# A change to a kernel

A Trainium2 kernel in raw Bass. Each change is traced through the code before it is run; then its result is given, and at the end why.

## The inputs

From the reference program:

~~~python
kernel_name = 'mk_perceiver_d1_seqx_r2_65d88d'
~~~

The reference program's inputs, by name, type and shape:

~~~text
x: float32 [1, 512, 512]
ctx_1024: float32 [1, 8192, 512]
L0_xattn_Wq: float32 [512, 1024]
L0_xattn_bq: float32 [1024]
L0_xattn_Wk: float32 [512, 1024]
L0_xattn_bk: float32 [1024]
L0_xattn_Wv: float32 [512, 1024]
L0_xattn_bv: float32 [1024]
L0_xattn_Wo: float32 [1024, 512]
L0_xattn_bo: float32 [512]
L0_attn_norm1_w: float32 [512]
L0_attn_norm2_w: float32 [512]
L0_attn_in_proj_w: float32 [2048, 512]
L0_attn_conv_w: float32 [1024, 1, 4]
L0_attn_conv_b: float32 [1024]
L0_attn_x_proj_w: float32 [64, 1024]
L0_attn_dt_proj_w: float32 [1024, 32]
L0_attn_dt_proj_b: float32 [1024]
L0_attn_A_log: float32 [1024, 16]
L0_attn_D: float32 [1024]
L0_attn_out_proj_w: float32 [512, 1024]
L0_attn_w1: float32 [2048, 512]
L0_attn_w3: float32 [2048, 512]
L0_attn_w2: float32 [512, 2048]
L0_ffn_router_w: float32 [16, 512]
L0_ffn_gate_up_w: float32 [16, 512, 1024]
L0_ffn_down_w: float32 [16, 512, 512]
L0_ffn_shared_gate_w: float32 [1024, 512]
L0_ffn_shared_up_w: float32 [1024, 512]
L0_ffn_shared_down_w: float32 [512, 1024]
~~~

## The kernel

This version passes the check below. Parts that the changes do not touch are left out, as marked.

~~~python
import math
import numpy as np
import concourse.bass as bass
from concourse import mybir
from contextlib import ExitStack
F32 = mybir.dt.float32
F16 = mybir.dt.float16
ALU = mybir.AluOpType
ACT = mybir.ActivationFunctionType
AX = mybir.AxisListType
P = 128
T = 512
D = 512
TT = T // P
# ... lines 15 to 17 left out
class Chain:
    def __init__(self, eng, sem):
        self.eng, self.sem, self.n = eng, sem, 0
# ... lines 21 to 23 left out
    def wait(self):
        self.eng.wait_ge(self.sem, self.n)
# ... lines 26 to 36 left out
    def sb(self, name, shape, dt=F32):
        return self.ctx.enter_context(self.nc.sbuf_tensor(f"{self.prefix}_{name}", shape, dt))
    def ps(self, name, shape, dt=F32):
        return self.ctx.enter_context(self.nc.psum_tensor(f"{self.prefix}_{name}", shape, dt))
    def sem(self, name):
        self.sems.append(self.nc.alloc_semaphore(f"{self.prefix}_{name}"))
        return self.sems[-1]
# ... lines 44 to 48 left out
NH = 16
DH = 64
S = 8192
CK = 512
NCK = S // CK
PAIRS = NH // 2
KT = S // P
WC = 2048
TW = 3
WT = TW * (NCK // 2 - 1)
def latent_queries(nc, keep, x, wq, bq, wk, wv, bk, ctxT, q_dram):
    with ExitStack() as ctx:
        m = Space(nc, ctx, "lq")
        N = NH * DH
# ... lines 63 to 68 left out
        bqc, bqs = m.sb("bqc", [P, PAIRS]), m.sb("bqs", [P, PAIRS])
        qf = m.sb("qf", [P, 4, T])
        qh, ql = keep.qh, [(keep.ch if j < 4 else keep.cl)[1][:, j % 4, :] for j in range(PAIRS)]
# ... lines 72 to 83 left out
        halves = [(w, slice(h * N // 2, (h + 1) * N // 2)) for w in range(3) for h in range(2)]
# ... lines 85 to 87 left out
        def _(sp):
            def load_context(n, sem):
                sp.dma_start(keep.cf[n][:, :, :], ctxT.rearrange("(c p) s -> p c s", p=P)[:, :, n * CK:(n + 1) * CK]
# ... lines 91 to 93 left out
            for n, (w, cols) in enumerate(halves):
# ... lines 95 to 98 left out
                src = (wq, wk, wv)[w].rearrange("(c p) n -> p c n", p=P)
                sp.dma_start(wf[n % 3][:, :, :], src[:, :, cols]).then_inc(w_in[n % 3], 16)
# ... lines 101 to 104 left out
            for js, low in ((slice(0, 4), keep.ch[1]), (slice(4, 8), keep.cl[1])):
                sp.wait_ge(ql_ready, js.stop)
                for s, q in enumerate((qh[:, js, :], low[:, :, :])):
                    sp.dma_start(q_dram[s].rearrange("(j p) t -> p j t", p=P)[:, js, :], q).then_inc(keep.q_out, 16)
# ... lines 109 to 113 left out
        def _(act):
            def split(n):
                w, cols = halves[n]
                act.wait_ge(w_in[n % 3], 16 * (n // 3 + 1))
                nc.scalar.activation(his[w][:, :, cols], wf[n % 3][:, :, :], ACT.Copy, scale=SW).then_inc(wh_ready, 1)
# ... lines 119 to 121 left out
            for c in range(DC):
                act.wait_ge(xT_ready, c + 1)
                nc.scalar.activation(xh[:, c, :], xT[:, c, :], ACT.Copy, scale=SA).then_inc(xh_ready, 1)
            split(1)
            act.wait_ge(c_in, 16)
            nc.scalar.activation(keep.ch[0][:, :, :], keep.cf[0][:, :, :], ACT.Copy, scale=SA).then_inc(ch_ready, 1)
            split(2)
            act.wait_ge(b_ready, 1)
            for j in range(PAIRS):
# ... lines 131 to 136 left out
                nc.scalar.activation(qh[:, j, :], qf[:, j % 4, :], ACT.Copy).then_inc(qh_ready, 1)
# ... lines 138 to 140 left out
        def _(dve):
            own = Chain(dve, own_dve)
            def split(n):
                w, cols = halves[n]
                dve.wait_ge(wh_ready, n + 1)
                nc.vector.scalar_tensor_tensor(los[w][:, :, cols], wf[n % 3][:, :, :], SW, his[w][:, :, cols],
# ... lines 147 to 165 left out
            for j in range(PAIRS):
                dve.wait_ge(qh_ready, j + 1)
                nc.vector.tensor_tensor(ql[j], qf[:, j % 4, :], qh[:, j, :],
# ... lines 169 to 172 left out
        def _(pe):
# ... lines 174 to 177 left out
            for j in range(PAIRS):
# ... lines 179 to 182 left out
                cols = slice(j * P, (j + 1) * P)
                product(nc, qp[:, j % 4, :], [p for c in range(DC) for p in
                                              three(wh[:, c, cols], wl[:, c, cols], xh[:, c, :], xl[:, c, :])]
                        ).then_inc(q_ready, 1)
LOG_P_MAX = math.log(256.0)
# ... lines 188 to 194 stand in the diff
        kf, vf = m.sb("kf", [P, 4, CK]), m.sb("vf", [P, 4, CK])
        ksh, ksl = ([m.sb(f"{n}{i}", [P, PAIRS, CK], F16) for i in range(2)] for n in ("ksh", "ksl"))
        vs = [m.sb(f"vs{i}", [P, NH, CK // P, 2 * DH], F16) for i in range(2)]
        tf = [m.sb(f"tf{i}", [P, WC]) for i in range(TW)]
# ... lines 199 to 205 stand in the diff
        t_in = [m.sem(f"t_in{i}") for i in range(TW)]
        t_out = [m.sem(f"t_out{i}") for i in range(TW)]
        th_ready, ts_ready, cs_ready = m.sem("th_ready"), m.sem("ts_ready"), m.sem("cs_ready")
        made = m.sem("made")
        c_in = [m.sem(f"c_in{i}") for i in range(2)]
        ch_ready, cl_ready = m.sem("ch_ready"), m.sem("cl_ready")
        k_ready, s1_ready = m.sem("k_ready"), m.sem("s1_ready")
        kf_ready, kl_ready, vl_ready, s1_max = m.sem("kf_ready"), m.sem("kl_ready"), m.sem("vl_ready"), m.sem("s1_max")
        tl_ready, v_ready = m.sem("tl_ready"), m.sem("v_ready")
# ... lines 215 to 222 stand in the diff
            return range(3 * burst, min(3 * burst + 3, PAIRS * TT))
        ctx_v = ctxT.rearrange("(c p) s -> p c s", p=P)
        def chunks(eng, chunk):
            chunk(0, 0, 0, None, {})
            with eng.Fori(0, NCK // 2 - 1) as i:
                for odd in (1, 0):
                    chunk(i * 2 + (2 - odd), odd, i + (1 - odd), i, {2: 0, 6: 1} if odd else {4: 2})
            chunk(NCK - 1, 1, NCK // 2 - 1, None, {})
        @block.sync
        def _(sp):
            def load_weights(i, e):
                sp.dma_start(tf[e][:, :], wpack[bass.ds(i * TW + e, 1), :, :]
                             .rearrange("o p n -> (o p) n")).then_inc(t_in[e], 16)
            def store_weights(i, e, more):
                sp.wait_ge(tl_ready, i * TW + e + 1)
                for s, t in enumerate((th, tl)):
                    sp.dma_start(wsplit[s].rearrange("p w n -> p (w n)")[:, bass.ds(i * (TW * WC) + e * WC, WC)],
# ... lines 240 to 242 left out
            def chunk(g, par, i, tiles, more):
                if more or g in (0, NCK - 3):
                    sp.wait_ge(ch_ready, g + 1)
                    sp.wait_ge(cl_ready, g + 1)
# ... lines 247 to 262 stand in the diff
                load_weights(0, e)
            chunk(0, 0, None, (), True)
            with sp.Fori(0, NCK // 2 - 2) as i:
                chunk(i * 2 + 1, 1, i, (0, 1), True)
                chunk(i * 2 + 2, 0, i, (2,), True)
            last = NCK // 2 - 2
# ... lines 269 to 282 stand in the diff
                nxt = 1 - par
                for n in range(8):
                    after = n == 1 and (i is not None or g == 0)
                    if after:
                        pool.wait_ge(cs_ready, g + 1)
                    e = tiles.get(n - 1)
                    if e is not None:
                        pool.wait_ge(ts_ready, i * TW + e + 1)
                    pool.wait_ge(kh_ready, PAIRS * g + n + 1)
                    nc.gpsimd.tensor_tensor(ksl[par][:, n, :], kf[:, n % 4, :], ksh[par][:, n, :],
                                            ALU.subtract).then_inc(kl_ready, 1)
                    pool.wait_ge(vh_ready, VT * g + n + 1)
                    kt, hs = n // 2, slice(n % 2 * 8, n % 2 * 8 + 8)
                    nc.gpsimd.tensor_tensor(vs[par][:, hs, kt, DH:2 * DH],
                                            vf[:, n % 4, :].rearrange("p (h d) -> p h d", d=DH),
                                            vs[par][:, hs, kt, 0:DH], ALU.subtract).then_inc(vl_ready, 1)
# ... lines 299 to 307 left out
        def _(act):
            def chunk(g, par, uses, i, tiles):
                act.wait_ge(k_out[par], 64 * (uses + 1))
                act.wait_ge(v_out[par], 16 * (uses + 1))
                for n in range(8):
                    act.wait_ge(k_ready, PAIRS * g + n + 1)
                    act.wait_ge(kl_ready, PAIRS * g + n + 1)
                    nc.scalar.activation(kf[:, n % 4, :], kp[:, :], ACT.Identity,
                                         bias=bks[:, n:n + 1], scale=1.0 / SW).then_inc(kf_ready, 1)
                    act.wait_ge(kf_ready, PAIRS * g + n + 1 + 2)
                    nc.scalar.activation(ksh[par][:, n, :], kf[:, n % 4, :], ACT.Copy).then_inc(kh_ready, 1)
                    act.wait_ge(v_ready, VT * g + n + 2)
                    kt, half = n // 2, n % 2
                    act.wait_ge(vl_ready, VT * g + n + 1)
                    nc.scalar.activation(vf[:, n % 4, :], vp[:, :], ACT.Copy, scale=1.0 / SW).then_inc(vf_ready, 1)
                    act.wait_ge(vf_ready, VT * g + n + 1 + 2)
                    nc.scalar.activation(
                        vs[par][:, half * 8:(half + 1) * 8, kt, 0:DH],
                        vf[:, n % 4, :].rearrange("p (h d) -> p h d", d=DH), ACT.Copy).then_inc(vh_ready, 1)
                    if n == 0 and (i is not None or g == 0):
                        nxt = 1 - par
                        if i is None:
                            act.wait_ge(keep.q_out, 64)
                        act.wait_ge(c_in[nxt], 16 * (uses + 1) + 16 * par)
                        nc.scalar.activation(ch[nxt][:, :, :], cf[nxt][:, :, :], ACT.Copy,
                                             scale=SA).then_inc(ch_ready, 1)
                        act.wait_ge(ch_ready, g + 2)
                        nc.scalar.activation(cf[nxt][:, :, :], cf[nxt][:, :, :], ACT.Copy,
                                             scale=SA).then_inc(cs_ready, 1)
                    if n in tiles:
                        e = tiles[n]
                        act.wait_ge(t_in[e], 16 * (i + 1))
                        act.wait_ge(t_out[e], 32 * (i + 1))
                        nc.scalar.activation(th[e][:, :], tf[e][:, :], ACT.Copy, scale=SW).then_inc(th_ready, 1)
                        act.wait_ge(th_ready, i * TW + e + 1)
# ... lines 343 to 349 stand in the diff
            dve.sem_inc(cl_ready, 1)
            dve.sem_inc(kf_ready, 2)
            dve.sem_inc(kl_ready, 4)
            dve.sem_inc(vl_ready, 4)
            dve.sem_inc(s1_max, 2)
            dve.sem_inc(v_ready, 1)
            dve.sem_inc(vf_ready, 2)
            for par in range(2):
                dve.sem_inc(k_out[par], 64)
                dve.sem_inc(v_out[par], 16)
                dve.sem_inc(c_in[par], 16)
            for e in range(TW):
                dve.sem_inc(t_out[e], 32)
            def maxima(g, tiles):
                for m in tiles:
                    if isinstance(g, int) and g == 0 and m < TT:
                        continue
                    dve.wait_ge(s1_ready, g * (PAIRS * TT * 2) + (m - TT + 1) * 2)
                    nc.vector.reduce_max(mx[:, bass.ds(g * (NH * TT) + 2 * (m - TT), 2)], s1[:, m % 3, :, :],
                                         AX.X).then_inc(s1_max, 1)
            def chunk(g, par, uses, i, tiles):
                for n in range(8):
# ... lines 372 to 381 stand in the diff
                                    LOG_P_MAX / SCORE / ONE_K, ALU.mult, ALU.add).then_inc(negm_ready, 1)
        @block.tensor
        def _(pe):
            def scores(g, par, tiles):
                for m in tiles:
                    if isinstance(g, int) and g == 0 and m < TT:
                        continue
                    j, t = (m // TT - 1) % PAIRS, m % TT
                    keys = ksh[par if m >= TT else 1 - par]
                    for e in range(2):
                        rows = slice(e * DH, (e + 1) * DH)
                        nc.tensor.matmul(s1[:, m % 3, e, :], keep.qh[rows, j, t * P:(t + 1) * P],
                                         keys[rows, j, :], start=True, stop=True,
                                         tile_position=(rows.start, 0)).then_inc(s1_ready, 1)
            def scores_free(g, tiles):
                if isinstance(g, int) and g == 0 and tiles[-1] < TT:
                    return
                pe.wait_ge(kh_ready, PAIRS * g + tiles[-1] // TT)
                pe.wait_ge(s1_max, g * (PAIRS * TT) + tiles[0] - TT + 2)
            def chunk(g, par, uses, i, tiles):
                def units(at, bank, pairs, done):
                    for k in range(12):
                        if at + k + 1 in BURSTS:
                            scores_free(g, tiles_of(BURSTS.index(at + k + 1)))
# ... lines 406 to 408 left out
                        if at + k + 1 in BURSTS:
                            scores(g, par, tiles_of(BURSTS.index(at + k + 1)))
                pe.wait_ge(ch_ready, g + 1)
                pe.wait_ge(cl_ready, g + 1)
                for n in range(8):
                    pe.wait_ge(kf_ready, PAIRS * g + n + 2)
                    cols = slice(n * P, (n + 1) * P)
                    units(24 * n, kp[:, :], [p for c in range(DC) for p in three(
                        keep.wkh[:, c, cols], keep.wkl[:, c, cols], ch[par][:, c, :], cl[par][:, c, :])], k_ready)
                    pe.wait_ge(vf_ready, VT * g + n + 2)
                    kt, half = n // 2, n % 2
                    tok, cols = slice(kt * P, (kt + 1) * P), slice(half * 512, (half + 1) * 512)
# ... lines 421 to 429 stand in the diff
RING = 8
FULL = 4
SUMS_AT, SCALE_AT, HIGH_AT, LOW_AT, CUT = 8, 14, 16, 18, 20
EPS1, EPS2 = 1e-5, 1e-6
LAG = 1
HP = KT // 2
SP = 4
HS = HP // SP
NST = 3
NQ = 4
# ... lines 440 to 446 stand in the diff
        k_cur = m.sb("k_cur", [P, S], F16)
        k_one = m.sb("k_one", [P, S], F16)
        vs = m.sb("vs", [P, KT, P], F16)
        ones = m.sb("ones", [P, 32], F16)
# ... lines 451 to 455 left out
        bvc, bvs, nw, nws = (m.sb(n, [P, k]) for n, k in (("bvc", PAIRS), ("bvs", PAIRS), ("nw", DC), ("nws", DC)))
# ... lines 457 to 467 left out
        ql_zero, none_ready, none_out = m.sem("ql_zero"), m.sem("none_ready"), m.sem("none_out")
        q_in, q_rest_in, const_ready = m.sem("q_in"), m.sem("q_rest_in"), m.sem("const_ready")
        k_in = [m.sem(f"k_in{i}") for i in range(NQ)]
        v_in = [m.sem(f"v_in{i}") for i in range(NQ)]
# ... lines 472 to 475 left out
        s_ready, oh_ready, ol_ready, y_ready = m.sem("s_ready"), m.sem("oh_ready"), m.sem("ol_ready"), m.sem("y_ready")
        w_in, next_in, made = m.sem("w_in"), m.sem("next_in"), m.sem("made")
        var_ready, sd_ready, h_ready = m.sem("var_ready"), m.sem("sd_ready"), m.sem("h_ready")
        hT_ready, hh_ready, hl_ready = m.sem("hT_ready"), m.sem("hh_ready"), m.sem("hl_ready")
# ... lines 480 to 492 stand in the diff
                    sp.dma_start(k[at:at + DH, cols],
                                 kd[s].rearrange("d h n -> d (h n)")[:, bass.ds(n * S + q * QK, QK)]).then_inc(k_in[q], 16)
            def load_values(n, q):
# ... lines 496 to 511 stand in the diff
                         none[:, :].unsqueeze(1).to_broadcast([P, SLOTS, 2 * D])).then_inc(none_out, 16)
            def load_next(h):
                for q in range(NQ):
                    sp.wait_ge(st_ready, h * HP + QP * (q + 1))
                    load_keys(h + 1, q)
                    sp.wait_ge(pv_done, h * HP + QP * (q + 1) + RING)
                    load_values(h + 1, q)
            def store(j, e):
                h = 2 * j + e
                sp.wait_ge(acc_read, 2 * h + 4)
                sp.dma_start(sums[:, bass.ds(h * T, T)],
                             parts[0:P:32, 1, :]).then_inc(o_out, 16)
                for n, a in enumerate((a0, a1)):
                    sp.dma_start(a[e * DH:(e + 1) * DH, :], parts[n * DH:(n + 1) * DH, 0, :]).then_inc(o_out, 16)
            def factors(j):
                sp.wait_ge(o_out, j * 96 + 144)
                sp.dma_start(dn, sums.rearrange("n (j p c) -> j p n c", p=P, c=8)[bass.ds(j, 1)]
                             .rearrange("o p n c -> p (o n) c")).then_inc(dn_in, 16)
                sp.wait_ge(r_ready, j + 1)
                sp.dma_start(r_dram.rearrange("(j p c) -> j p c", p=P, c=8)[bass.ds(j, 1)]
                             .rearrange("o p c -> p (o c)"), dn[:, 0, :]).then_inc(r_out, 16)
                sp.wait_ge(r_out, j * 16 + 16)
                for e in range(2):
                    sp.dma_start(rb[e * DH:(e + 1) * DH, :],
                                 r_dram[bass.ds(j * (2 * T) + e * T, T)].partition_broadcast(DH)).then_inc(rb_in, 16)
            with sp.Fori(0, PAIRS - 1) as j:
# ... lines 538 to 541 left out
            load_next(NH - 2)
            store(PAIRS - 1, 0)
            sp.wait_ge(st_ready, (NH - 1) * HP + 2 * QP)
            load_split(sp, wsplit, W.O, k_cur[:, 0:2 * WC], k_one[:, 0:2 * WC], w_in)
            store(PAIRS - 1, 1)
            factors(PAIRS - 1)
            sp.wait_ge(pl_ready, NH * HP + RING)
            sp.dma_start(xs, x.rearrange("(t p) d -> p t d", p=P)).then_inc(small_in, 16)
            sp.wait_ge(st_ready, NH * HP)
            load_split(sp, wsplit, W.IN, keep.big[2][:, :], keep.big[3][:, :], next_in)
            sp.wait_ge(none_out, 16)
            sp.wait_ge(next_in, 32)
        @block.gpsimd
# ... lines 555 to 562 stand in the diff
            identity(nc, pool, ident, made)
        def turns(eng, step, steps, cut, end=None):
            for s in range(cut):
                step(0, s)
            with eng.Fori(0, NH - 1) as h:
                for s in range(cut, steps + cut):
                    step(h, s)
                if end:
                    end(h)
            for s in range(cut, steps):
                step(NH - 1, s)
            if end:
                end(NH - 1)
        def pair_turns(eng, step, end, late, once):
# ... lines 577 to 579 left out
            with eng.Fori(0, PAIRS - 1) as j:
                for e in range(2):
                    for s in range(CUT, HP + CUT):
                        step(2 * j + e, s)
                        if s == HP + 2:
                            end(2 * j + e)
                        if e and s - HP in late:
                            late[s - HP](j)
            for s in range(CUT, HP + CUT):
                step(NH - 2, s)
                if s == HP + 2:
                    end(NH - 2)
            for s in range(CUT, HP):
                step(NH - 1, s)
            end(NH - 1)
        @block.scalar
        def _(act):
            def hi(h, s):
                g = h * HP + s
                act.wait_ge(pf_ready, g + 1)
                act.wait_ge(pv_done, g + 1)
                nc.scalar.activation(ph[:, s % RING, :, :], pf[:, s % FULL, :, :], ACT.Copy).then_inc(ph_ready, 1)
            def pair(h, s):
                g = h * HP + s
                act.wait_ge(st_ready, g + 1)
                act.wait_ge(pl_ready, g + 1 + RING - FULL)
                nc.scalar.activation(pf[:, s % FULL, :, :], st[:, s % HP % NST, :, :], ACT.Exp,
                                     scale=SCORE).then_inc(pf_ready, 1)
                if s and (s - 1) % 8 not in DVE_HI:
                    hi(h, s - 1)
            def high(j):
# ... lines 611 to 616 stand in the diff
            nc.scalar.activation(both[1][:, :, :], both[0][:, :, :], ACT.Sqrt).then_inc(sd_ready, 1)
            for c in range(DC):
                act.wait_ge(hT_ready, c + 1)
                nc.scalar.activation(keep.hh[:, c, :], hT[c], ACT.Copy, scale=nws[:, c:c + 1]).then_inc(hh_ready, 1)
# ... lines 621 to 627 stand in the diff
            dve.sem_inc(o_out, 48)
            def scaled():
                dve.wait_ge(vec_in, 32)
                nc.vector.tensor_scalar(bvs[:, :], bvc[:, :], SA, None, ALU.mult).then_inc(consts, 1)
                nc.vector.tensor_scalar(nws[:, :], nw[:, :], SA, None, ALU.mult).then_inc(consts, 1)
                dve.wait_ge(consts, 2)
            def pair(h, s):
                g = h * HP + s
                if s % 8 in DVE_HI:
# ... lines 637 to 639 left out
                    dve.wait_ge(ph_own, h * (HP - act_highs(HP)) + s + 1 - act_highs(s + 1))
                else:
                    dve.wait_ge(ph_ready, h * act_highs(HP) + act_highs(s + 1))
                nc.vector.tensor_tensor(pl[:, s % RING, :, :], pf[:, s % FULL, :, :], ph[:, s % RING, :, :],
                                        ALU.subtract).then_inc(pl_ready, 1)
            def end(h):
                dve.wait_ge(pv_done, h * HP + HP + RING)
# ... lines 647 to 660 left out
            def low(j):
                dve.wait_ge(oh_ready, j + 1)
                nc.vector.scalar_tensor_tensor(ol[:, bass.ds(j, 1), :].rearrange("p o t -> p (o t)"), a0,
                                               bvs[:, bass.ds(j, 1)], oh[:, bass.ds(j, 1), :].rearrange("p o t -> p (o t)"),
                                               ALU.add, ALU.subtract).then_inc(ol_ready, 1)
            pair_turns(dve, pair, end, {SUMS_AT: reciprocals, SCALE_AT: scale, LOW_AT: low}, scaled)
            reciprocals(PAIRS - 1)
            scale(PAIRS - 1)
            low(PAIRS - 1)
            own.n = 4 * PAIRS
# ... lines 671 to 703 left out
        def _(pe):
            def values(h, d):
                step = range(SP * d, SP * (d + 1))
                for s in step:
                    if s % QP == 0:
                        pe.wait_ge(v_in[s // QP], 16 * (h + 1))
                    pe.wait_ge(pl_ready, h * HP + s + 1 + RING)
                    if s == 0:
                        pe.wait_ge(acc_read, h * 2 + 1)
                    for e in range(2):
                        nc.tensor.matmul(acc[:, 0, :], vs[:, 2 * s + e, :], ph[:, s % RING, e, :],
                                         start=(s == 0 and e == 0), stop=False)
                for s in step:
                    for e in range(2):
                        for c in range(2):
                            to = slice(e * DH + c * 32, e * DH + (c + 1) * 32)
                            nc.tensor.matmul(acc[to, 0, :], vs[:, 2 * s + e, c * 32:(c + 1) * 32],
                                             pl[:, s % RING, e, :], start=False, stop=(s == HP - 1),
                                             tile_position=(0, to.start))
                for s in step:
                    if s == 0:
                        pe.wait_ge(acc_read, h * 2 + 2)
                    for n, (p, half) in enumerate((p, half) for p in (ph, pl) for half in range(2)):
                        last = nc.tensor.matmul(acc[n * 32:(n + 1) * 32, 1, :], ones[:, :], p[:, s % RING, half, :],
                                                start=(s == 0), stop=(s == HP - 1), tile_position=(0, n * 32))
                    last.then_inc(pv_done, 1)
# ... lines 730 to 739 stand in the diff
                elif not isinstance(g, int) or g >= NST:
                    pe.wait_ge(pf_ready, g - NST + 1)
                q = bass.ds((h + ahead) * T, T)
                for e in range(2):
                    tile = slice((2 * w + e) * P, (2 * w + e + 1) * P)
                    nc.tensor.matmul(st[:, w % NST, e, :], k_cur[:, tile], qh[:, q], start=True, stop=False)
                    last = nc.tensor.matmul(st[:, w % NST, e, :], k_one[:, tile], ql[:, q], start=False, stop=True)
                last.then_inc(st_ready, 1)
            def step(h, d):
                ahead, w = divmod(d, HS)
                for s in range(SP * w, SP * (w + 1)):
                    scores(h, ahead, s)
                if d >= LAG:
                    values(h, d - LAG)
            pe.wait_ge(q_in, 64)
            turns(pe, step, HS, LAG)
            for d in range(HS - LAG, HS):
                values(NH - 1, d)
            pe.wait_ge(pf_ready, NH * HP)
            pe.wait_ge(w_in, 32)
            for j in range(PAIRS):
                pe.wait_ge(ol_ready, j + 1)
                for t in range(TT):
                    tok = slice(t * P, (t + 1) * P)
                    last = product(nc, yp[t], three(oh[:, j, tok], ol[:, j, tok], woh[:, j, :], wol[:, j, :]),
                                   start=(j == 0), stop=(j == PAIRS - 1))
                    if j == PAIRS - 1:
                        last.then_inc(y_ready, 1)
            pe.wait_ge(made, 2)
            pe.wait_ge(acc_read, 2 * NH + 2)
# ... lines 770 to 782 left out
def load_split(eng, wsplit, where, hi, lo, sem):
    at, n = where
    for s, t in enumerate((hi, lo)):
        eng.dma_start(t, wsplit[s][:, at:at + n, :].rearrange("p w n -> p (w n)")).then_inc(sem, 16)
UNSCALE = 1.0 / (SA * SW)
def row_factor(nc, dve, own, src, st, mv, var, sd, rs, tmp, var_ready, sd_ready, n, eps, rms, rows_in=None):
    for t in range(TT):
        if rows_in:
            dve.wait_ge(rows_in[t], 16)
        own.inc(nc.vector.bn_stats(st[:, t, :], src[:, t, :]))
# ... lines 793 to 814 left out
def transpose_rows(nc, src, dst, ident, ready):
    for c in range(DC):
        for t in range(TT):
            last = nc.tensor.transpose(dst[:, c, t * P:(t + 1) * P], src[:, t, c * P:(c + 1) * P], ident[:, :])
        last.then_inc(ready, 1)
def product(nc, out, pairs, start=True, stop=True):
    for n, (a, b) in enumerate(pairs):
# ... lines 822 to 826 left out
DIC = DI // P
DS = 16
DR = 32
# ... lines 830 to 832 left out
def scan_rows(keep, first):
    return [keep.big[first + q // 4][:, q % 4 * WC:(q % 4 + 1) * WC].bitcast(F32)
            .rearrange("p (n t) -> p n t", t=T) for q in range(PASSES)]
def mamba_inputs(nc, keep, convw, convb, dtb, xd_dram, wsplit):
    with ExitStack() as ctx:
# ... lines 838 to 845 left out
        ds = m.sb("ds", [3 * DR, T], F16)
# ... lines 847 to 857 left out
        halves = (slice(0, DIC // 2), slice(DIC // 2, DIC))
# ... lines 859 to 863 left out
        def _(sp):
# ... lines 865 to 867 left out
            load_split(sp, wsplit, W.SMALL, sh[:, :], sl[:, :], small_in)
            for n, s in enumerate((0, 1, 0)):
                at = DIC * 64 + 64
                sp.dma_start(dtw[n * DR:(n + 1) * DR, :], wsplit[s][0:DR, W.SMALL[0], at:at + DI]).then_inc(dtw_in, 16)
# ... lines 872 to 874 left out
            for q, dst in enumerate(scan_rows(keep, 0)):
# ... lines 876 to 881 left out
        def _(act):
            def conv_out(c):
# ... lines 884 to 888 left out
                nc.scalar.activation(xih[:, c, :], keep.xin[:, c, :], ACT.Copy, scale=SA).then_inc(xih_ready, 1)
            after = {c + 1 + c // 2: c for c in range(DIC)}
            for f in range(2 * DIC):
                if f == LAST:
                    act.wait_ge(xd_ready, 1)
                    nc.scalar.activation(xd[:, :], xdp[:, :], ACT.Copy, scale=UNSCALE).then_inc(xd_read, 1)
                    act.wait_ge(xd_read, 1)
                    for n in range(2):
                        nc.scalar.activation(ds[n * DR:(n + 1) * DR, :], xd[0:DR, :], ACT.Copy, scale=SA).then_inc(dh_ready, 1)
# ... lines 898 to 904 left out
                    for n, half in enumerate(halves):
# ... lines 906 to 908 left out
                if f < DIC:
                    nc.scalar.activation(xp[:, f, 3:], zp[:, f % 4, :], ACT.Copy, scale=UNSCALE).then_inc(p_read, 1)
# ... lines 911 to 949 left out
        def _(pe):
# ... lines 951 to 956 left out
            for f in range(2 * DIC):
# ... lines 958 to 968 left out
                cols = slice(f * P, (f + 1) * P)
# ... lines 970 to 977 left out
def mamba_scan(nc, keep, a_log, dskip, xd_dram, wsplit):
    with ExitStack() as ctx:
        m = Space(nc, ctx, "ms")
        bb, cc = (scan_rows(keep, first) for first in (0, 2))
# ... lines 982 to 993 left out
        tiles = [op[:, t, :] for t in range(TT - 1)] + [hs[:, 0, 0, :]]
# ... lines 995 to 1008 left out
        def wait_states(eng, i):
            if i % PASSES in POOL_OUT:
                eng.wait_ge(scanned, i + 1)
            else:
                eng.wait_ge(dve_hc, i + 1 - pool_passes(i))
        def wait_outputs(eng, i):
            if i % PASSES in POOL_OUT:
                eng.wait_ge(pool_hc, pool_passes(i + 1))
            else:
                eng.wait_ge(dve_hc, i + 1 - pool_passes(i))
# ... lines 1019 to 1060 left out
        def _(act):
            def high(f):
                act.wait_ge(y_ready, f + 1)
                nc.scalar.activation(keep.yh[:, f, :], y[:, f % 2, :], ACT.Copy).then_inc(yh_ready, 1)
# ... lines 1065 to 1149 left out
def load_gates(eng, keep, wsplit, cols, sem):
    for n, at in enumerate((W.W1[0], W.W3[0])):
        for s in range(2):
            eng.dma_start(keep.big[2 * n + s].rearrange("p (c n) -> p c n", c=DC)[:, :, cols],
                          wsplit[s][:, at:at + DC, cols]).then_inc(sem, 16)
def second_norm(nc, keep, n2w, wsplit):
    with ExitStack() as ctx:
# ... lines 1157 to 1175 left out
        def _(act):
# ... lines 1177 to 1179 left out
            for c in range(DC):
                act.wait_ge(hT_ready, c + 1)
                nc.scalar.activation(keep.hh[:, c, :], hT[:, c, :], ACT.Copy, scale=nws[:, c:c + 1]).then_inc(hh_ready, 1)
# ... lines 1183 to 1202 left out
EH = 512
# ... lines 1204 to 1211 left out
def gated_mlp(nc, keep, wsplit, gate_up, down):
    with ExitStack() as ctx:
# ... lines 1214 to 1237 left out
        def _(act):
            for f in range(DFC):
# ... lines 1240 to 1243 left out
                if f:
                    act.wait_ge(mf_ready, f)
                    nc.scalar.activation(mh[:, f - 1, :], mf[:, (f - 1) % 2, :], ACT.Copy).then_inc(mh_ready, 1)
            act.wait_ge(mf_ready, DFC)
            nc.scalar.activation(mh[:, DFC - 1, :], mf[:, (DFC - 1) % 2, :], ACT.Copy).then_inc(mh_ready, 1)
            act.wait_ge(next_in, 32)
            nc.scalar.activation(ex.gh[0], ex.gf[0], ACT.Copy, scale=SW).then_inc(next_h, 1)
# ... lines 1251 to 1284 left out
        def _(pe):
            for f in range(DFC):
                cols = slice(f * P, (f + 1) * P)
# ... lines 1288 to 1311 left out
def experts(nc, keep, xs_dram, ys_dram, wsplit, gate_up, down, out):
    with ExitStack() as ctx:
# ... lines 1314 to 1321 left out
        ident16, before, ones = (m.sb(n, [P, P], F16) for n in ("ident16", "before", "ones"))
        shape = [P, TT, NE]
        lg, rank, eq, one, two, sig, row, below = (
            m.sb(n, shape) for n in ("lg", "rank", "eq", "one", "two", "sig", "row", "below"))
        mask = m.sb("mask", shape, F16)
        top, first = m.sb("top", [P, TT]), m.sb("first", [P, TT])
# ... lines 1328 to 1331 left out
        number, done, whose = m.sb("number", [P, OVER]), m.sb("done", [P, OVER, NE]), m.sb("whose", [P, OVER])
# ... lines 1333 to 1346 left out
        count = op[:, 1, 0:NE]
# ... lines 1348 to 1374 left out
        def _(sp):
            at = DIC * 64
            for s, r in enumerate((rh, rl)):
                sp.dma_start(r.rearrange("p c n -> p (c n)"), wsplit[s][:, W.SMALL[0], at:at + DC * NE]).then_inc(w_in, 16)
# ... lines 1379 to 1400 left out
            def load_rows(s):
# ... lines 1402 to 1405 left out
                sp.dma_start(xr[s % 2][:, :], xs_dram[own_slot(s), :]).then_inc(x_in[s % 2], 16)
# ... lines 1407 to 1433 left out
        def _(pool):
# ... lines 1435 to 1456 left out
            for par in range(2):
                pool.wait_ge(y_out[par], 16 * ((SLOTS + 1 - par) // 2))
            for t in range(TT):
                for k, place in enumerate((place1, place2)):
                    nc.gpsimd.indirect_dma_start(
                        out=yg[:, t, k, :], out_offset=None, in_=ys_dram,
                        in_offset=bass.IndirectOffsetOnAxis(ap=place[:, t:t + 1], axis=0)).then_inc(fetched[t], 16)
        @block.scalar
        def _(act):
            def split_down(w, p):
                cs = slice(2 * p, 2 * p + 2)
                nc.scalar.activation(dh[w % 2][:, cs, :], df[w % 3][:, cs, :], ACT.Copy, scale=SW).then_inc(dh_ready, 1)
            def split_gates(w, cs):
                par = w % 2
                if cs[0] == 0:
                    act.wait_ge(g_in[w % 3], 16 * arrivals(w))
                for c in cs:
                    nc.scalar.activation(gh[par][:, c, :], gf[w % 3][:, c, :], ACT.Copy, scale=SW).then_inc(gh_ready, 1)
            def down_in(w):
                act.wait_ge(d_in[w % 3], 16 * arrivals(w))
            def high(h, j):
                act.wait_ge(mf_ready, h * EHC + j + 1 + 2)
                nc.scalar.activation(mh[:, j, :], mf[:, j, :], ACT.Copy).then_inc(mh_ready, 1)
# ... lines 1480 to 1495 left out
            def rows(s):
                act.wait_ge(sx_ready, s + 1)
                nc.scalar.activation(xt[s % 2][:, :, :], sxt, ACT.Copy).then_inc(xt_ready, 1)
            def high_slot(s):
                act.wait_ge(smt_ready, s + 1)
                nc.scalar.activation(smh[:, :, :], smt, ACT.Copy).then_inc(smh_ready, 1)
            def result(s):
# ... lines 1503 to 1505 left out
                nc.scalar.activation(yc[s % 2][:, :], op[:, s % TT, :], ACT.Copy, scale=UNSCALE).then_inc(yc_ready, 1)
# ... lines 1507 to 1523 left out
            for c in range(DC):
                act.wait_ge(hT_ready, c + 1)
                nc.scalar.activation(keep.hh[:, c, :], op[:, c, :], ACT.Copy, scale=SA).then_inc(hh_ready, 1)
            nc.scalar.activation(ah[:, :, 0, :], keep.a[:, :, :], ACT.Copy, scale=SA).then_inc(ah_ready, 1)
# ... lines 1528 to 1537 left out
        def _(dve):
# ... lines 1539 to 1543 left out
            def split_down(w, p):
                cs, par = slice(2 * p, 2 * p + 2), w % 2
# ... lines 1546 to 1548 left out
            def split_gates(w, cs):
                par = w % 2
# ... lines 1551 to 1587 left out
            def places():
# ... lines 1589 to 1611 left out
                own.done(nc.vector.reduce_sum(whose[:, :], done[:, :, :], AX.X))
                nc.vector.tensor_scalar(expert[:, :], whose[:, :], float(NE - 1), None, ALU.min).then_inc(expert_ready, 1)
            def chosen_rows(ts):
                for t in ts:
                    dve.wait_ge(fetched[t], 16 * TOP)
                    for k, g in enumerate((g1, g2)):
# ... lines 1618 to 1676 left out
        def _(pe):
# ... lines 1678 to 1684 left out
            def down_shared(h):
                w = h * (SETS - 1)
                pe.wait_ge(dl_ready, w * 2 + 2)
                for t in range(TT):
                    tok = slice(t * P, (t + 1) * P)
# ... lines 1690 to 1700 left out
            def shared(h):
                w = h * (SETS - 1)
                pe.wait_ge(gl_ready, w * DC + DC)
                for j in range(EHC):
                    for half, bank, free, ready in ((0, gp, sg_ready, g_ready), (1, up, mf_ready, u_ready)):
                        cols = slice(half * EH + j * P, half * EH + (j + 1) * P)
# ... lines 1707 to 1717 left out
                        product(nc, bank[:, j % 2, :], [p for c in range(DC) for p in
                                                        three(gh[w % 2][:, c, cols], gl[w % 2][:, c, cols],
# ... lines 1720 to 1738 left out
            def project(s, half, bank):
                w, x = s + 1, xt[s % 2]
                cols = slice(half * EH, (half + 1) * EH)
                for c in range(DC):
                    if half == 0:
                        pe.wait_ge(gl_ready, w * DC + c + 1)
                    last = product(nc, bank, three(x[:, c, :], x[:, DC + c, :], gh[w % 2][:, c, cols],
                                                   gl[w % 2][:, c, cols]), start=(c == 0), stop=(c == DC - 1))
# ... lines 1747 to 1787 left out
            for t in range(TT):
                tok = slice(t * P, (t + 1) * P)
# ... lines 1790 to 1802 left out
def program(nc, x, ctxT, wq, bq, wk, bk, wv, bv, bo, n1w, n2w, convw, convb, dtb, a_log, dskip, wpack, gate_up,
            down, out):
    def scratch(name, shape, dt=F32):
        return nc.dram_tensor(name, shape, dt).ap()
    q_dram = scratch("q_dram", [2, NH * DH, T], F16)
    kd = scratch("kd", [2, DH, NH, S], F16)
# ... lines 1809 to 1820 stand in the diff
        keep.wkh, keep.wkl, keep.wvh, keep.wvl = (m.sb(n, [P, DC, NH * DH], F16) for n in ("wkh", "wkl", "wvh", "wvl"))
        keep.qh = m.sb("qh", [P, PAIRS, T], F16)
        keep.cf = [m.sb(f"cf{i}", [P, DC, CK]) for i in range(2)]
        keep.ch, keep.cl = ([m.sb(f"{n}{i}", [P, DC, CK], F16) for i in range(2)] for n in ("ch", "cl"))
# ... lines 1825 to 1831 stand in the diff
        keep.big = [m.sb(f"big{i}", [P, 4 * WC], F16) for i in range(4)]
# ... lines 1833 to 1839 stand in the diff
            keep.yh, keep.yl = (m.sb(n, [P, DIC, T], F16) for n in ("yh", "yl"))
            mamba_inputs(nc, keep, convw, convb, dtb, xd_dram, wsplit)
            with ExitStack() as output:
                keep.outl = Space(nc, output, "output").sb("outl", [P, DIC, D], F16)
                mamba_scan(nc, keep, a_log, dskip, xd_dram, wsplit)
                second_norm(nc, keep, n2w, wsplit)
        gated_mlp(nc, keep, wsplit, gate_up, down)
        experts(nc, keep, xs_dram, ys_dram, wsplit, gate_up, down, out)
# ... lines 1848 to 1850 left out
def layout(inputs):
# ... lines 1852 to 1867 left out
    out = dict(
        x=a["x"][0], ctxT=a["ctx_1024"][0].T, wq=g("Wq"), bq=columns(g("bq")), wk=g("Wk"), bk=columns(g("bk")),
        wv=g("Wv"), bv=columns(g("bv")), bo=g("bo"), n1w=columns(b("norm1_w")), n2w=columns(b("norm2_w")),
        convw=b("conv_w").reshape(DIC, P, 4).transpose(1, 0, 2), convb=columns(b("conv_b")),
        dtb=columns(b("dt_proj_b")), a_log=b("A_log").reshape(DIC, P, DS).transpose(1, 0, 2), dskip=columns(b("D")),
        wpack=packed.reshape(P, WT, WC).transpose(1, 0, 2), gate_up=gate_up, down=down)
# ... lines 1874 to 1885 left out
~~~

## The check

Each version is built for the chip and then run in the instruction-level simulator with its race detector on. The run must end, and the outputs must be finite and agree with the reference within bounds. A version can fail by a data race, a semaphore race, a deadlock, NaN or inf, wrong values, a read of memory that it has not written, or a refusal by the build. The simulator fills memory that was never written with NaN and refuses most reads of bytes that still belong to an earlier tile.

## Change 1, to the kernel above

~~~diff
--- before.py
+++ after.py
@@ -188,7 +188,7 @@
 ONE_K = 256.0
 SCORE = 1.0 / (SA * SA * 8)
 BURSTS = (18, 36, 54, 71, 88, 105, 122, 139, 156, 173, 190)
-def context_keys_values(nc, keep, ctxT, kd, vd, m_dram, wpack, wsplit):
+def context_keys_values(nc, keep, ctxT, kd, vd, mrow, wpack, wsplit):
     with ExitStack() as ctx:
         m = Space(nc, ctx, "kv")
         cf, ch, cl, bks = keep.cf, keep.ch, keep.cl, keep.bks
@@ -199,7 +199,6 @@
         th, tl = ([m.sb(f"{n}{i}", [P, WC], F16) for i in range(TW)] for n in ("th", "tl"))
         mx = m.sb("mx", [P, NCK * NH * TT])
         mr, negm = m.sb("mr", [P, NH * TT]), m.sb("negm", [P, NH * TT])
-        mrow = m.sb("mrow", [NH * TT, P], F16)
         ident = m.sb("ident", [P, P])
         kp, vp = m.ps("kp", [P, CK]), m.ps("vp", [P, CK])
         s1 = m.ps("s1", [P, 3, 2, CK])
@@ -215,8 +214,8 @@
         kh_ready, vh_ready, vf_ready = m.sem("kh_ready"), m.sem("vh_ready"), m.sem("vf_ready")
         k_out = [m.sem(f"k_out{i}") for i in range(2)]
         v_out = [m.sem(f"v_out{i}") for i in range(2)]
-        mr_ready, negm_ready, mt_ready, mrow_ready, m_out = (
-            m.sem(n) for n in ("mr_ready", "negm_ready", "mt_ready", "mrow_ready", "m_out"))
+        first_ready, mr_ready, negm_ready, mt_ready = (
+            m.sem(n) for n in ("first_ready", "mr_ready", "negm_ready", "mt_ready"))
         block = ctx.enter_context(nc.Block())
         VT = 2 * (CK // P)
         def tiles_of(burst):
@@ -247,16 +246,18 @@
                     sp.dma_start(cf[par][:, :, :], ctx_v[:, :, bass.ds(g * CK + 2 * CK, CK)]).then_inc(c_in[par], 16)
                 for e in tiles[:1]:
                     store_weights(i, e, more)
-                done = PAIRS * (g + 1) + 4
-                sp.wait_ge(kl_ready, done)
-                sp.wait_ge(vl_ready, done)
                 at = g * CK if isinstance(g, int) else i * (2 * CK) + (2 - par) * CK
-                sp.dma_start(vd.rearrange("h p s -> p h s")[:, :, bass.ds(at, CK)],
-                             vs[par].rearrange("p h t c -> p h (t c)")).then_inc(v_out[par], 16)
-                for s, ks in enumerate((ksh, ksl)):
-                    for hd in range(2):
-                        sp.dma_start(kd[s].rearrange("d (j e) n -> d j e n", e=2)[:, :, hd, bass.ds(g * CK, CK)],
-                                     ks[par][hd * DH:(hd + 1) * DH, :, :]).then_inc(k_out[par], 16)
+                for js in (range(0, 6), range(6, 8)) if isinstance(g, int) and g == NCK - 1 else (range(0, 8),):
+                    done = PAIRS * g + js.stop + 4
+                    sp.wait_ge(kl_ready, done)
+                    sp.wait_ge(vl_ready, done)
+                    kts = slice(js.start // 2, js.stop // 2)
+                    sp.dma_start(vd.rearrange("h p s -> p h s")[:, :, bass.ds(at + kts.start * P, len(js) // 2 * P)],
+                                 vs[par][:, :, kts, :].rearrange("p h t c -> p h (t c)")).then_inc(v_out[par], 16)
+                    for s, ks in enumerate((ksh, ksl)):
+                        for hd in range(2):
+                            sp.dma_start(kd[s].rearrange("d (j e) n -> d j e n", e=2)[:, js.start:js.stop, hd, bass.ds(g * CK, CK)],
+                                         ks[par][hd * DH:(hd + 1) * DH, js.start:js.stop, :]).then_inc(k_out[par], 16)
                 for e in tiles[1:]:
                     store_weights(i, e, more)
             for e in range(TW):
@@ -269,14 +270,11 @@
             chunk(NCK - 3, 1, last, (0, 1), False)
             chunk(NCK - 2, 0, last, (2,), False)
             chunk(NCK - 1, 1, None, (), False)
-            sp.wait_ge(mrow_ready, 1)
-            sp.dma_start(m_dram.rearrange("(r p) -> r p", p=P), mrow[:, :]).then_inc(m_out, 16)
-            sp.wait_ge(m_out, 16)
             for e in range(TW):
                 sp.wait_ge(t_out[e], 32 * (NCK // 2))
             for par in range(2):
-                sp.wait_ge(k_out[par], 64 * (NCK // 2 + 1))
-                sp.wait_ge(v_out[par], 16 * (NCK // 2 + 1))
+                sp.wait_ge(k_out[par], 64 * (NCK // 2 + 1 + par))
+                sp.wait_ge(v_out[par], 16 * (NCK // 2 + 1 + par))
         @block.gpsimd
         def _(pool):
             def chunk(g, par, uses, i, tiles):
@@ -343,7 +341,7 @@
                         nc.scalar.activation(tf[e][:, :], tf[e][:, :], ACT.Copy, scale=SW).then_inc(ts_ready, 1)
             chunks(act, chunk)
             act.wait_ge(mt_ready, 1)
-            nc.scalar.activation(mrow[:, :], kp[0:NH * TT, 0:P], ACT.Copy).then_inc(mrow_ready, 1)
+            nc.scalar.activation(mrow[:, :], kp[0:NH * TT, 0:P], ACT.Copy)
         @block.vector
         def _(dve):
             dve.sem_inc(ch_ready, 1)
@@ -372,10 +370,15 @@
                     for burst, at in enumerate(BURSTS):
                         if 24 * n < at <= 24 * n + 24:
                             maxima(g, tiles_of(burst))
+                            if isinstance(g, int) and g == NCK - 1 and burst == 5:
+                                dve.wait_ge(s1_max, g * PAIRS * TT + 2)
+                                nc.vector.reduce_max(mr[:, :], mx[:, 0:g * NH * TT].rearrange("p (c n) -> p n c", c=g),
+                                                     AX.X).then_inc(first_ready, 1)
             chunks(dve, chunk)
             maxima(NCK, range(TT))
             dve.wait_ge(s1_max, NCK * PAIRS * TT + 2)
-            nc.vector.reduce_max(mr[:, :], mx.rearrange("p (c n) -> p n c", c=NCK), AX.X).then_inc(mr_ready, 1)
+            dve.wait_ge(first_ready, 1)
+            nc.vector.tensor_tensor(mr[:, :], mr[:, :], mx[:, (NCK - 1) * NH * TT:], ALU.max).then_inc(mr_ready, 1)
             dve.wait_ge(mr_ready, 1)
             nc.vector.tensor_scalar(negm.rearrange("p (j e t) -> p j t e", e=2, t=TT),
                                     mr.rearrange("p (j t e) -> p j t e", e=2, t=TT), -1.0 / ONE_K,
@@ -421,9 +424,10 @@
                     units(24 * n + 12, vp[:, :], [p for c in range(DC) for p in three(
                         ch[par][:, c, tok], cl[par][:, c, tok], keep.wvh[:, c, cols], keep.wvl[:, c, cols])], v_ready)
             chunks(pe, chunk)
-            for tiles in (range(0, 3), range(3, 4)):
-                scores_free(NCK, tiles)
-                scores(NCK, 1, tiles)
+            for t in range(TT):
+                pe.wait_ge(kh_ready, PAIRS * NCK)
+                pe.wait_ge(s1_max, NCK * (PAIRS * TT) + t - TT)
+                scores(NCK, 1, range(t, t + 1))
             pe.wait_ge(made, 2)
             pe.wait_ge(negm_ready, 1)
             nc.tensor.transpose(kp[0:NH * TT, 0:P], negm[:, :], ident[:, :]).then_inc(mt_ready, 1)
@@ -440,7 +444,7 @@
 DVE_HI = (1, 3, 5, 7)
 def act_highs(n):
     return n // 8 * (8 - len(DVE_HI)) + sum(k not in DVE_HI for k in range(n % 8))
-def attention(nc, keep, x, q_dram, m_dram, kd, vd, sums, r_dram, bv, bo, n1w, wsplit, xs_dram):
+def attention(nc, keep, x, q_dram, mrow, kd, vd, sums, r_dram, bv, bo, n1w, wsplit, xs_dram):
     with ExitStack() as ctx:
         m = Space(nc, ctx, "at")
         qh, ql = keep.big[2], keep.big[3]
@@ -480,13 +484,14 @@
         block = ctx.enter_context(nc.Block())
         QP = HP // NQ
         QK = S // NQ
+        CONST_PAIRS = (0, 2, QP, 2 * QP, 3 * QP)
+        def load_queries(eng, first, end, sem):
+            src = q_dram.rearrange("s (h d) t -> s d h t", d=DH)
+            for q, s, at in ((qh, 0, 0), (ql, 1, 0), (qh, 0, DH)):
+                eng.dma_start(q[at:at + DH, first * T:end * T].rearrange("d (h t) -> d h t", t=T),
+                              src[s][:, first:end, :]).then_inc(sem, 16)
         @block.sync
         def _(sp):
-            src = q_dram.rearrange("s (h d) t -> s d h t", d=DH)
-            def load_queries(first, end, sem):
-                for q, s, at in ((qh, 0, 0), (ql, 1, 0), (qh, 0, DH)):
-                    sp.dma_start(q[at:at + DH, first * T:end * T].rearrange("d (h t) -> d h t", t=T),
-                                 src[s][:, first:end, :]).then_inc(sem, 16)
             def load_keys(n, q):
                 cols = slice(q * QK, (q + 1) * QK)
                 for k, s, at in ((k_cur, 0, 0), (k_cur, 1, DH), (k_one, 0, 0)):
@@ -496,16 +501,14 @@
                 sp.dma_start(vs[:, q * 2 * QP:(q + 1) * 2 * QP, :].rearrange("p k c -> p (k c)"),
                              vd.rearrange("h p s -> p h s")[:, bass.ds(n, 1), q * QK:(q + 1) * QK]
                              .rearrange("p h s -> p (h s)")).then_inc(v_in[q], 16)
-            load_queries(0, 1, q_in)
             for q in range(NQ):
                 load_keys(0, q)
-                if q == 0:
-                    sp.wait_ge(ql_zero, 1)
-                    sp.dma_start(ql[DH:DH + 1, :], m_dram.rearrange("(o n) -> o n", o=1)).then_inc(q_in, 16)
                 load_values(0, q)
+            sp.wait_ge(ql_zero, 2)
+            sp.dma_start(ql[DH:DH + 1, T:].rearrange("o (r p) -> o r p", p=P), mrow[TT:, :].unsqueeze(0)).then_inc(q_rest_in, 16)
             sp.dma_start(bvc[:, :], bv).then_inc(vec_in, 16)
             sp.dma_start(nw[:, :], n1w).then_inc(vec_in, 16)
-            load_queries(1, NH, q_rest_in)
+            load_queries(sp, 1, NH, q_rest_in)
             sp.dma_start(bob, bo.partition_broadcast(P)).then_inc(small_in, 16)
             sp.wait_ge(none_ready, 1)
             sp.dma_start(xs_dram.rearrange("(s p) n -> p s n", p=P),
@@ -555,8 +558,8 @@
         def _(pool):
             own = Chain(pool, const_ready)
             own.done(nc.gpsimd.memset(ones[:, :], 1.0))
-            for q in range(NQ):
-                cols = slice(q * QK, (q + 1) * QK)
+            for first, end in zip(CONST_PAIRS, CONST_PAIRS[1:] + (HP,)):
+                cols = slice(first * 2 * P, end * 2 * P)
                 own.done(nc.gpsimd.memset(k_one[DH:P, cols], 0.0))
                 own.done(nc.gpsimd.memset(k_one[DH:DH + 1, cols], ONE_K))
             nc.gpsimd.memset(none[:, :], 0.0).then_inc(none_ready, 1)
@@ -611,6 +614,9 @@
                 act.wait_ge(s_ready, j + 1)
                 nc.scalar.activation(oh[:, bass.ds(j, 1), :].rearrange("p o t -> p (o t)"), a0, ACT.Identity,
                                      bias=bvs[:, bass.ds(j, 1)]).then_inc(oh_ready, 1)
+            load_queries(act, 0, 1, q_in)
+            act.wait_ge(ql_zero, 1)
+            act.dma_start(ql[DH:DH + 1, 0:T].rearrange("o (r p) -> o r p", p=P), mrow[0:TT, :].unsqueeze(0)).then_inc(q_in, 16)
             pair_turns(act, pair, lambda h: None, {HIGH_AT: high}, lambda: act.wait_ge(consts, 2))
             high(PAIRS - 1)
             act.wait_ge(var_ready, 1)
@@ -621,7 +627,8 @@
         @block.vector
         def _(dve):
             own = Chain(dve, own_dve)
-            nc.vector.memset(ql[DH:P, :], 0.0).then_inc(ql_zero, 1)
+            nc.vector.memset(ql[DH:P, 0:T], 0.0).then_inc(ql_zero, 1)
+            nc.vector.memset(ql[DH:P, T:], 0.0).then_inc(ql_zero, 1)
             dve.sem_inc(pl_ready, RING)
             dve.sem_inc(pv_done, RING)
             dve.sem_inc(acc_read, 2)
@@ -730,10 +737,11 @@
             def scores(h, ahead, w):
                 g = (h + ahead) * HP + w
                 if ahead and w == 0:
-                    pe.wait_ge(q_rest_in, 48)
+                    pe.wait_ge(q_rest_in, 64)
                 if w % QP == 0:
                     pe.wait_ge(k_in[w // QP], 48 * (h + ahead + 1))
-                    pe.wait_ge(const_ready, 3 + 2 * (w // QP))
+                if w in CONST_PAIRS:
+                    pe.wait_ge(const_ready, 3 + 2 * CONST_PAIRS.index(w))
                 if w < HP % NST:
                     if not isinstance(g, int) or g:
                         pe.wait_ge(pf_ready, g - HP % NST + 1)
@@ -1809,12 +1817,12 @@
     vd = scratch("vd", [NH, P, S], F16)
     wsplit = scratch("wsplit", [2, P, WT, WC], F16)
     sums = scratch("sums", [4, NH * T])
-    m_dram = scratch("m_dram", [NH * T], F16)
     r_dram = scratch("r_dram", [NH * T])
     xd_dram = scratch("xd_dram", [2 * DS, T])
     xs_dram, ys_dram = scratch("xs_dram", [SLOTS * P, 2 * D], F16), scratch("ys_dram", [SLOTS * P, D])
     ending = ExitStack()
     whole = Space(nc, ending, "whole")
+    mrow = whole.sb("mrow", [NH * TT, P], F16)
     with ExitStack() as outer:
         m = Space(nc, outer, "first")
         keep = Keep()
@@ -1825,7 +1833,7 @@
         keep.bkc, keep.bks = m.sb("bkc", [P, PAIRS]), m.sb("bks", [P, PAIRS])
         keep.q_out = whole.sem("q_out")
         latent_queries(nc, keep, x, wq, bq, wk, wv, bk, ctxT, q_dram)
-        context_keys_values(nc, keep, ctxT, kd, vd, m_dram, wpack, wsplit)
+        context_keys_values(nc, keep, ctxT, kd, vd, mrow, wpack, wsplit)
     with ExitStack() as outer:
         m = Space(nc, outer, "keep")
         keep = Keep()
@@ -1833,7 +1841,7 @@
         keep.x1, keep.a = m.sb("x1", [P, TT, D]), m.sb("a", [P, TT, D])
         keep.hidden = m.sb("hidden", [P, 2 * DC, T], F16)
         keep.hh, keep.hl = keep.hidden[:, 0:DC, :], keep.hidden[:, DC:2 * DC, :]
-        attention(nc, keep, x, q_dram, m_dram, kd, vd, sums, r_dram, bv, bo, n1w, wsplit, xs_dram)
+        attention(nc, keep, x, q_dram, mrow, kd, vd, sums, r_dram, bv, bo, n1w, wsplit, xs_dram)
         with ExitStack() as inner:
             m = Space(nc, inner, "mamba")
             keep.xin, keep.zs, keep.delta = (m.sb(n, [P, DIC, T]) for n in ("xin", "zs", "delta"))
~~~

### Trace

1. Hunks in order.
   - `context_keys_values` takes `mrow` instead of `m_dram`, and its local `mrow` goes.
   - Semaphores: `mrow_ready` and `m_out` go, `first_ready` comes.
   - SP stores: chunk 15 is stored in two parts; the targets of `k_out[1]` and `v_out[1]` rise.
   - SP tail: the `mrow` store and its waits go. ACT: the `mrow` write loses its increment.
   - DVE: the maximum is split into 15 chunks early, then one `tensor_tensor` with the last 64 columns.
   - PE: the four trailing score tiles are issued one at a time with new `s1_max` waits.
   - `attention`: `load_queries` for head 0 moves to ACT; row DH of `ql` comes straight from `mrow` in two DMAs; `ql_zero` counts 2; `q_rest_in` is waited at 64; `CONST_PAIRS` sets five constant pieces.
   - `program`: `m_dram` goes, and `mrow` [64, 128] F16 sits in `whole`.

2. Split store. For g = 15, `js` is 0..5 and then 6..7. The waits are 120+6+4 = 130 and 120+8+4 = 132. `kl_ready` and `vl_ready` start at 4 and gain 8 per chunk, so 130 means n = 0..5 are done. `kts` is 0:3, then 3:4; n = 5 gives kt = 2, second half, so token tiles 0..2 are complete. Widths are 384 and 128, at offsets 0 and 384. Of the stored buffers, ACT and Pool meanwhile write only `ksh`/`ksl` pairs 6, 7 and `vs` kt = 3, which are disjoint bytes. This closes.

3. Store counts. Parity 0 has 8 chunks plus the seed: 64*9. Parity 1 has 7 chunks, two parts and the seed: 64*10 = `64 * (NCK // 2 + 1 + par)`. `v_out` matches at 16*9 and 16*10. ACT's wait in chunk 15 is 64*8, which is the seed plus seven chunks. These agree.

4. Early maximum. `BURSTS[5]` = 105 falls in n = 4. By then DVE has issued tiles m up to 17 of chunk 15. The wait is 15*32+2 = 482, the seed of 2 plus 480 tiles, exactly columns 0:960 of `mx`. The view has c = 15, n = 64, matching `mr`. The later `tensor_tensor` waits for 514 and for `first_ready` 1, and reads `mx[:, 960:]`, 64 columns. Both same-engine reads are covered by waits.

5. PE tail. The old form was `scores_free(NCK, tiles)`, waiting for `s1_max` at 512 + 0 - 4 + 2 = 510 before m = 0..2. With the seed of 2 that is 508 finished maxima, meaning every earlier tile. The new form is `pe.wait_ge(s1_max, NCK * (PAIRS * TT) + t - TT)`: 508, 509, 510, 511 for t = 0..3. Less the seed, 506, 507, 508, 509 tiles have been read.

6. Is a distance of three enough? The slot is `s1[:, m % 3, e, :]`, and m restarts at each chunk. Number the tiles by k = 32g + m - 4. The last burst of chunk 15 is `tiles_of(10)`, m = 30 and 31, k = 506 and 507, slots 0 and 1. Tile t = 0 is called with m = 0, k = 508, slot 0. Since 32 is not a multiple of 3, the ring breaks here: slot 0 was last used two tiles back, not three.

7. t = 0: 506 finished maxima cover k = 0..505. Tile k = 506, in slot 0, is not among them. PE may therefore write `s1[:, 0, 0, :]` while DVE has yet to read or is reading it in `nc.vector.reduce_max(..., s1[:, m % 3, :, :], AX.X)` for m = 30. t = 1: 507 cover k = 0..506, while slot 1 holds k = 507, also unread. t = 2: slot 2 was last used by m = 29, k = 505, covered. t = 3: slot 0 holds k = 508, and 509 finished cover it.

8. Does another wait close this? `pe.wait_ge(kh_ready, PAIRS * NCK)` is 128, given by ACT after its key work for n = 7. That work hangs on `k_ready` (the unit ending at step 180) and `kl_ready`, not on DVE's maxima of m = 30 and 31. Tiles 30 and 31 are issued at step 190, in the value unit of n = 7. After them PE has only the rest of that unit's twelve steps. Its waits on `kf_ready` and `vf_ready` came earlier. `s1_ready` orders PE before DVE, not DVE before PE's next write. Nothing printed orders DVE's read of m = 30 before the new matmul.

9. How likely is the overlap? DVE cannot begin m = 30 before its scores are made, and reads 1024 PSUM columns at about one per cycle, over 1 µs. PE needs a few 512-column matmuls, around 0.2 µs each warm. The write reaches the bank during or before the read. The Trainium skill's PSUM page also makes a TensorE write and a VectorE read of one bank and quadrant at once a collision. The values could be wrong too, but the unordered pair comes first.

10. `mrow` hand-over. ACT's write has no increment; its readers are in the next block. The closing behaviour of `nc.Block()` and of `Space` is left out, so this stays undecided. It comes after the PE tail in any case.

11. `mrow[0:TT, :].unsqueeze(0)` has a leading dimension of 1 and steps partitions in the second. The Trainium skill's DMA page says that an SBUF-side pattern stepping partitions in a non-leading dimension builds and mis-addresses; whether a leading size of 1 is dropped first is not printed. This is a second risk, to values or to the build.

12. `attention` counts. `q_in` gets 48 + 16 = 64, all from ACT. `q_rest_in` gets 16 + 48 = 64, and PE waits 64. The first `ql` memset gives 1 before ACT's row DMA, and the second gives 2 before SP's. `CONST_PAIRS` is (0, 2, 8, 16, 24), with column ends 512, 2048, 4096, 6144, 8192; the waits of 3, 5, 7, 9, 11 match one increment for `ones` and two per piece. These close.

13. Weighing: the tail's slot reuse at t = 0 and t = 1 is unordered on every schedule and is met in the second phase, ahead of the `mrow` transfers. The partition-stepping source is the only rival, if the build objects to it. The forecast is a data race on `s1` between PE's matmul and DVE's `reduce_max`.

Verdict before the run: it fails with a data race (chance of passing: 4 in 100).

### Result

The version was refused by the build.

~~~text
ValueError: I-3274: neuron-cc cannot compile the DMA traced at kernel.py:508. Its source access pattern on whole_mrow is [[1, 1], [480, 16], [1, 480]] ([step, count] in elements, after Bass reshaped it to match the other side), starting at element 512. Dim 0 has a step of 1, but dim 0 on SB visits partitions, which are 128 elements apart in this tensor. To stay inside one partition, make that partition dim 0 with a count of 1 and put the steps in later dims, for example tile[p : p + 1, :].rearrange("o (a b) -> o a b", b=...). To visit several partitions, step a multiple of 128 elements, or issue one DMA for each step of dim 0.
  line 1892, in kernel: result = run_bass_kernel_spmd(nc, [arrays], core_ids=[0])
~~~

## Trying a fix

Step 11 names this. Element 512 is row `TT`, so the message means SP's `mrow[TT:, :].unsqueeze(0)`: 60 rows of 128, recut as 16 by 480, with the size-1 dimension in the partition's place. ACT's `mrow[0:TT, :]` slips alike. Each row needs its own DMA and 16 counts. Steps 6 to 8 also find two tail waits one count short; both are mended.

~~~diff
--- before.py
+++ after.py
@@ -427,5 +427,5 @@
             for t in range(TT):
                 pe.wait_ge(kh_ready, PAIRS * NCK)
-                pe.wait_ge(s1_max, NCK * (PAIRS * TT) + t - TT)
+                pe.wait_ge(s1_max, NCK * (PAIRS * TT) + t - TT + 1)
                 scores(NCK, 1, range(t, t + 1))
             pe.wait_ge(made, 2)
@@ -506,5 +506,6 @@
                 load_values(0, q)
             sp.wait_ge(ql_zero, 2)
-            sp.dma_start(ql[DH:DH + 1, T:].rearrange("o (r p) -> o r p", p=P), mrow[TT:, :].unsqueeze(0)).then_inc(q_rest_in, 16)
+            for r in range(TT, NH * TT):
+                sp.dma_start(ql[DH:DH + 1, r * P:(r + 1) * P], mrow[r:r + 1, :]).then_inc(q_rest_in, 16)
             sp.dma_start(bvc[:, :], bv).then_inc(vec_in, 16)
             sp.dma_start(nw[:, :], n1w).then_inc(vec_in, 16)
@@ -617,5 +618,6 @@
             load_queries(act, 0, 1, q_in)
             act.wait_ge(ql_zero, 1)
-            act.dma_start(ql[DH:DH + 1, 0:T].rearrange("o (r p) -> o r p", p=P), mrow[0:TT, :].unsqueeze(0)).then_inc(q_in, 16)
+            for r in range(TT):
+                act.dma_start(ql[DH:DH + 1, r * P:(r + 1) * P], mrow[r:r + 1, :]).then_inc(q_in, 16)
             pair_turns(act, pair, lambda h: None, {HIGH_AT: high}, lambda: act.wait_ge(consts, 2))
             high(PAIRS - 1)
@@ -738,5 +740,5 @@
                 g = (h + ahead) * HP + w
                 if ahead and w == 0:
-                    pe.wait_ge(q_rest_in, 64)
+                    pe.wait_ge(q_rest_in, 48 + 16 * (NH - 1) * TT)
                 if w % QP == 0:
                     pe.wait_ge(k_in[w // QP], 48 * (h + ahead + 1))
@@ -760,5 +762,5 @@
                 if d >= LAG:
                     values(h, d - LAG)
-            pe.wait_ge(q_in, 64)
+            pe.wait_ge(q_in, 48 + 16 * TT)
             turns(pe, step, HS, LAG)
             for d in range(HS - LAG, HS):
~~~

Every row copy now has one partition in dim 0 on both sides. The counts close at 48 + 64 = 112 for `q_in` and 48 + 960 = 1008 for `q_rest_in`. The tail waits become 509 to 512, which cover the slot users 506, 507, 505 and 508 without waiting on later tiles. Open risks are the unprinted block end that must order ACT's `mrow` write before its readers, and the space that `mrow` holds in later phases. A pass is more likely than not. Chance of passing: 73 in 100.

The patched version passed the check.

The pass confirms that one DMA per row builds, with right values and counts. The tail waits were not tested alone, and nothing was run on a chip. The patch cures the fault but gives up one DMA per range: 4 and 60 row copies. "Each row needs its own DMA" is too strong: staging through DRAM also serves. "without waiting on later tiles" is false: 511 and 512 cover tiles 508 and 509, where 508 and 511 would do.

## Why change 1 failed

The rule that decides is the message's: on SBUF, dim 0 must hold one partition or step whole partitions, and the later dims must stay inside a partition. Here dim 0 is a leftover dimension of size 1, and the later dims, 16 by 480, run over 60 rows of 128. The DMA page of the Trainium skill gives the same addressing rule, but says that such a pattern builds and that neuron-cc rejects only the plain transposed form; the message disagrees on the build. Before the change, `mrow[:, :]` went to `m_dram` with its partitions in dim 0, and the load into `ql` read flat DRAM, so neither side walked partitions in a later dimension.

On a chip. The build refuses this version, so no program exists and nothing reaches a chip.

The trace in hindsight. Step 11 quoted the ACT line's operand, not the SP one that the message names, but the form and the addressing rule were right. It then left open whether the leading size 1 is dropped. Step 13 called it "the only rival" and ranked it below the race, by phase. A build refusal comes before any simulated race, so that ranking was wrong.

The race of steps 5 to 9 holds by recount: less the seed of 2, 506 and 507 finished maxima at t = 0 and t = 1 leave tiles 506 and 507 uncovered. No run shows it, because the refused version never ran and the patched version raised all four waits by one. Step 10's open point, `mrow` written without an increment, did not fail in the patched version, which leaves that write as it was.

To carry over. For each side of a DMA that lies in SBUF, write out the pattern after it is reshaped to match the other side. Check that dim 0 steps whole partitions or holds one partition with a count of 1, and that the later dims stay inside a partition. A change that replaces a DRAM round trip by a direct copy from many partitions into one is a likely place for this fault. Rank a fault that the build can refuse ahead of any race.
